# A change to a kernel

A Trainium2 kernel in raw Bass. Each change is traced through the code before it is run; then its result is given, and at the end why.

## The inputs

From the reference program:

~~~python
kernel_name = 'mk_adj_resnorm_d1_adj_r2_e34f85'
_drawn_inputs = setup_inputs
def setup_inputs(seed: int=0):
    np.random.seed(seed)
    _w = jnp.asarray
    def _rec_inputs():
        import jax
        import jax.numpy as jnp
        _gk = jax.random.key(seed)
        x = 7.22e-05 + 1 * jax.random.normal(jax.random.fold_in(_gk, 1), (8, 1024, 256), jnp.float32)
        _a = jax.random.bernoulli(jax.random.fold_in(_gk, 2), 0.00390625, (1024, 1024))
        _a = jnp.logical_or(_a, jnp.swapaxes(_a, -1, -2))
        _a = jnp.logical_or(_a, jnp.eye(1024, dtype=bool))
        _af = _a.astype(jnp.float32)
        _af = _af * jax.random.uniform(jax.random.fold_in(_gk, 3), (1024, 1024), jnp.float32, 0.05, 0.00390622)
        adj = _af
        return (x, adj)
    x, adj = _rec_inputs()
    def _L0_gnn_setup():
        import jax, jax.numpy as jnp
        import numpy as np
        B, N, D, T = (64, 128, 256, 3)
        def _lin(v, W, b):
            return jnp.einsum('...i,oi->...o', v, W) + b
        key = jax.random.key(seed)
        ks = jax.random.split(key, 12)
        s2 = 1.0 / np.sqrt(2 * D)
        s1 = 1.0 / np.sqrt(D)
        return {'x': jax.random.normal(ks[0], (B, N, D), jnp.float32), 'in_mat': jax.random.uniform(ks[1], (N, N), jnp.float32) / N, 'out_mat': jax.random.uniform(ks[2], (N, N), jnp.float32) / N, 'w3_w': jax.random.normal(ks[3], (D, 2 * D), jnp.float32) * s2, 'w3_b': jnp.zeros((D,), jnp.float32), 'u3_w': jax.random.normal(ks[4], (D, D), jnp.float32) * s1, 'u3_b': jnp.zeros((D,), jnp.float32), 'w4_w': jax.random.normal(ks[5], (D, 2 * D), jnp.float32) * s2, 'w4_b': jnp.zeros((D,), jnp.float32), 'w5_w': jax.random.normal(ks[6], (D, 2 * D), jnp.float32) * s2, 'w5_b': jnp.zeros((D,), jnp.float32), 'u5_w': jax.random.normal(ks[7], (D, D), jnp.float32) * s1, 'u5_b': jnp.zeros((D,), jnp.float32)}
    _L0_gnn_all = _L0_gnn_setup()
    _L0_gnn_in = {k: v for k, v in _L0_gnn_all.items() if k in ('w3_w', 'w3_b', 'u3_w', 'u3_b', 'w4_w', 'w4_b', 'w5_w', 'w5_b', 'u5_w', 'u5_b')}
    del _L0_gnn_all
    return {'x': x, 'adj': adj, 'L0_gnn_w3_w': _L0_gnn_in['w3_w'], 'L0_gnn_w3_b': _L0_gnn_in['w3_b'], 'L0_gnn_u3_w': _L0_gnn_in['u3_w'], 'L0_gnn_u3_b': _L0_gnn_in['u3_b'], 'L0_gnn_w4_w': _L0_gnn_in['w4_w'], 'L0_gnn_w4_b': _L0_gnn_in['w4_b'], 'L0_gnn_w5_w': _L0_gnn_in['w5_w'], 'L0_gnn_w5_b': _L0_gnn_in['w5_b'], 'L0_gnn_u5_w': _L0_gnn_in['u5_w'], 'L0_gnn_u5_b': _L0_gnn_in['u5_b']}
def setup_inputs(seed=0):
    import zlib
    import numpy as np
    out = dict(_drawn_inputs(seed))
    spreads = {'L0_gnn_w3_b': (0.0, 0.46),
     'L0_gnn_u3_b': (0.0, 0.407),
     'L0_gnn_w4_b': (0.0, 0.8),
     'L0_gnn_w5_b': (0.0, 0.1),
     'L0_gnn_u5_b': (0.0, 0.1)}
    factors = {'L0_gnn_w3_w': 2.983, 'L0_gnn_w4_w': 7.184}
    for name, (base, spread) in spreads.items():
        noise = np.random.default_rng([zlib.crc32(name.encode()), seed]).standard_normal(out[name].shape)
        drawn = base * np.exp(spread * noise) if base else spread * noise
        out[name] = jnp.asarray(drawn.astype(out[name].dtype))
    for name, factor in factors.items():
        out[name] = (out[name] * factor).astype(out[name].dtype)
    return out
~~~

## The kernel

This version passes the check below. Parts that the changes do not touch are left out, as marked.

~~~python
from contextlib import ExitStack
import concourse.bass as bass
from concourse import mybir
F32 = mybir.dt.float32
F32R = mybir.dt.float32r
ALU = mybir.AluOpType
ACT = mybir.ActivationFunctionType
P = 128
STEPS = 3
EPS = 1e-5
DMA = 16
EXCHANGE = 16 * DMA
FIRST, HOME = 16512, 17920
STREAM, S3, A12, S4 = (0, 0), (0, 1), (1, 0), (1, 1)
TILE = {"B11": 0, "T4": 0, "B21": 1, "T3": 1, "T2": 2, "T1": 3, "B22": 4}
MOVING = ((2, 3), (1, 4))
def gnn_program(nc, x, adj, w3_w, w3_b, u3_w, u3_b, w4_w, w4_b, w5_w, w5_b, u5_w, u5_b, out):
    B, N, D = x.shape
    Q, SQ = 4, 32
    KT = N // P
    DT = D // P
    CH = 512
    CHUNKS = N // CH
    TAIL = CH // P
    KC = KT // 2
    PAIRS = B // 2
    POS = 2 * STEPS
    assert CHUNKS == 2 and DT == 2 and B % 2 == 0 and N % CH == 0
    with ExitStack() as ctx:
        def sb(name, shape, dt=F32):
            return ctx.enter_context(nc.sbuf_tensor(name, shape, dt))
        def sem(name):
            return ctx.enter_context(nc.semaphore(name))
# ... lines 34 to 47 left out
        moments = sb("moments", [P, TAIL, 2])
        smalls = 4 * (P + 5 * DT + 3 * DT + 2 * KT + 6 * KT + 8 * KT + 2 * TAIL)
        large_home = sb("large_home", [P, (HOME - FIRST - smalls) // 4])
        adj_ops = sb("adj_ops", [P, 2, 2, KC, CHUNKS, CH], F32R)
        with nc.sbuf_tensor("adjT", [P, KT, CHUNKS, CH], F32) as adjT:
            pass
        adj_sums = sb("adj_sums", [P, KT, CHUNKS, CH], F32R)
        W = ("u3", "w4", "dz", "w5", "u5")
        w_hi = {w: sb(f"{w}T_hi", [P, DT, D], F32R) for w in W}
        w_lo = {w: sb(f"{w}T_lo", [P, DT, D], F32R) for w in W}
        tiles = sb("node_tiles", [P, 5, 2, CH], F32R)
        with nc.sbuf_tensor("weight_rows", [P, 4, 2 * CH], F32) as weight_rows:
            pass
        agg = sb("agg", [P, 2, 2, DT, CH], F32R)
        hT = [sb(f"hT{i}", [P, Q, DT, N // Q]) for i in range(2)]
        rbuf = sb("rbuf", [P, Q, CH])
        h_nodes = sb("h_nodes", [P, Q, DT, KT, SQ])
        x_in = sb("x_in", [P, KT, D])
        x_res = sb("x_res", [P, KT, D])
        held = sb("held", [P, 3, CH])
        saved = [nc.dram_tensor(f"saved_{q}", [P, 2, KC, CH], F32, kind="Internal").ap() for q in ("A11", "A22")]
        slot = [ctx.enter_context(nc.psum_tensor(f"slot{i}", [P, DT, CH], F32)) for i in range(4)]
        X, Z, Y = slot[0][:, 0, :], slot[0][:, 1, :], slot[1][:, 0, :]
        held_1, held_2, held_5 = (held[:, i, :] for i in range(3))
        def halves_of(t):
            return [t.rearrange("p a b -> p (a b)")[:, i * N:(i + 1) * N] for i in range(2)]
        adj_row = halves_of(rbuf[:]) + halves_of(h_nodes[:].rearrange("p i a k d -> p i (a k d)"))
        adj_row += halves_of(x_res[:]) + halves_of(hT[1][:].rearrange("p r a n -> p r (a n)"))
        w_row = {w: weight_rows[:, i, :].rearrange("p (a i) -> p a i", a=DT) for i, w in enumerate(("w3", "w4", "w5"))}
        w_row["dz"] = w_row["w3"]
        w_row["u3"] = weight_rows[:, 3, 0:CH].rearrange("p (a i) -> p a i", a=DT)
        w_row["u5"] = held[:, 0, :].rearrange("p (a i) -> p a i", a=DT)
        bias_row = held[0:5 * DT, 1, 0:P]
        A11_f, A12_f, A21_f, A22_f = (adjT[:, K * KC:(K + 1) * KC, c, :] for c in range(CHUNKS) for K in range(2))
        S2_f, S4_f, S3_f, S1_f = A11_f, A12_f, A21_f, A22_f
        S2_lo, S1_hi = (adj_sums[:, 0:KC, c, :] for c in range(CHUNKS))
        S2_hi, S1_lo = (adj_sums[:, KC:KT, c, :] for c in range(CHUNKS))
        s_adj = [sem(f"adj_row_loaded{j}") for j in range(KT)]
        s_w = sem("weights_loaded")
        s_b = sem("biases_loaded")
        s_x_half = sem("first_half_of_first_x_loaded")
        s_xin = sem("x_in_loaded")
# ... lines 90 to 96 stand in the diff
        s_ident = sem("ident_ready")
        s_half = sem("minus_half_ready")
        s_adjT = sem("adj_transposed")
        s_adj_hi = sem("adj_hi_ready")
        s_adj_lo = sem("adj_lo_ready")
        s_adj_f = sem("adj_kept_whole")
        s_row0_f = sem("adj_row0_kept_whole")
        s_S_f = sem("adj_sums_ready")
        s_S_hi = sem("adj_sums_hi_ready")
        s_S_lo = sem("adj_sums_lo_ready")
        s_wsum = sem("weight_halves_added")
        s_wdiff = sem("dz_is_w3_minus_w4")
        s_wT = sem("weights_transposed")
        s_w_hi = sem("weights_hi_ready")
        s_w_lo = sem("weights_lo_ready")
        s_bias_in = sem("bias_transposed")
        s_bias = sem("bias_ready")
        s_nat_hi = sem("first_nodes_hi_ready")
        s_nat_lo = sem("first_nodes_lo_ready")
        s_end_V = sem("last_V_done")
        s_end_cand = sem("last_candidate_ready")
        s_end_diff = sem("last_candidate_minus_h")
        s_end_step = sem("last_z_times_difference")
        s_end_zh = sem("last_z_times_h")
        s_end_kept = sem("last_h_minus_z_times_h")
        s_end_var = sem("last_moments_ready")
        s_end_eps = sem("last_var_eps_ready")
        s_end_rstd = sem("last_rstd_ready")
        s_end_h = sem("last_h_updated")
        s_end_T = sem("last_h_transposed")
        s_end_out = sem("last_rows_ready")
        s_A = sem("first_aggregate_done")
        s_P = {m: sem(f"P{m}_done") for m in range(1, 8)}
        s_S = sem("S_done")
        s_R = sem("R_done")
        s_Z = sem("Z_done")
        s_Va = sem("V_of_aggregate_done")
        s_V = sem("V_done")
        s_prep = sem("exchanged")
        s_fin = sem("final_exchanged")
        s_held1 = sem("P1_held")
        s_held2 = sem("U2_held")
        s_held5 = sem("P5_held")
        s_op_hi = {m: sem(f"{m}_hi_ready") for m in TILE}
        s_op_lo = {m: sem(f"{m}_lo_ready") for m in TILE}
        s_T = {m: sem(f"{m}_whole") for m in ("T1", "T2", "T4", "T3")}
        s_C11 = sem("C11_whole")
        s_C12 = sem("C12_whole")
        s_C22 = sem("C22_whole")
        s_C_hi = [[sem(f"C{c}{a}_hi_ready") for a in range(DT)] for c in range(CHUNKS)]
        s_C_lo = [[sem(f"C{c}{a}_lo_ready") for a in range(DT)] for c in range(CHUNKS)]
# ... lines 148 to 152 left out
        s_blocks = sem("blocks_transposed")
# ... lines 154 to 180 left out
        def natural(K, a, fresh):
            ks = slice(K * KC, (K + 1) * KC)
            return (features(x_in[:], a) if fresh else exchanged(a))[:, ks]
        def by_feature(t):
            return t.rearrange("p (k i d) -> p k i d", k=KC, i=Q)
        def operand(m, low):
            return by_feature(tiles[:, TILE[m], low, :])
# ... lines 188 to 209 left out
        def last_rows(t, c, h):
            return t[B - 1, :, :].rearrange("(t h c n) d -> h c n t d", t=TAIL, h=2, c=CHUNKS)[h][c]
# ... lines 212 to 217 left out
        def turns(eng, turn):
            turn(0, 0, first=True)
            with eng.Fori(0, PAIRS - 1) as p:
                for pos in range(1, POS):
                    turn(p, pos)
                turn(p + 1, 0)
            for pos in range(1, POS):
                turn(PAIRS - 1, pos, last=True)
        def kind(pos, first, last):
            return (pos == 0 and not first) or pos == POS - 1, pos in (0, POS - 1), not (last and pos == POS - 1)
        block = ctx.enter_context(nc.Block())
        @block.sync
        def _(sp):
# ... lines 231 to 233 left out
            def load_adj(j):
                sp.dma_start(adj_row[j], adj[j * P:(j + 1) * P, :]).then_inc(s_adj[j], DMA)
            def load_x_in(n):
                sp.dma_start(x_in[:], nat(x, n)).then_inc(s_xin, DMA)
            def load_x_res(n):
                sp.dma_start(x_res[:], nat(x, n)).then_inc(s_xres, DMA)
            def exchange_to_nodes(done, n, moved):
                for c in range(CHUNKS):
                    sp.wait_ge(done, nth(n, c))
                    for r in (2 * c, 2 * c + 1):
                        for i in range(Q):
                            sp.dma_start(h_nodes[r * SQ:(r + 1) * SQ, i, :, :, :].rearrange("p a k d -> p (a k d)"),
                                         rbuf[i * SQ:(i + 1) * SQ, r, :]).then_inc(moved, DMA)
            def exchange_to_features(i_h, blocks, n):
                for half_ in range(2):
                    sp.wait_ge(s_blocks, nth(n, half_))
                    for i in (2 * half_, 2 * half_ + 1):
                        for r in range(Q):
                            sp.dma_start(hT[i_h][i * SQ:(i + 1) * SQ, r, :, :].rearrange("p a n -> p (a n)"),
                                         blocks[r * SQ:(r + 1) * SQ, i, :]).then_inc(s_prep, DMA)
            for j in range(KC):
                load_adj(j)
            x_0 = nat(x, 0)
            sp.dma_start(x_in[:, 0:KC, :], x_0[:, 0:KC, :]).then_inc(s_x_half, DMA)
            sp.dma_start(x_in[:, KC:KT, :], x_0[:, KC:KT, :]).then_inc(s_xin, DMA)
            for j in range(KC, KT):
                load_adj(j)
            for w, src in (("w3", w3_w), ("w4", w4_w), ("w5", w5_w), ("u3", u3_w), ("u5", u5_w)):
                sp.dma_start(w_row[w], src.rearrange("(a p) i -> p a i", p=P)).then_inc(s_w, DMA)
            exchange_to_features(0, rbuf, 0)
            sp.wait_ge(s_nat_lo, 2)
            load_x_in(1)
            sp.wait_ge(s_adj_lo, 2 * KT)
            sp.dma_start(saved[0], whole_home(STREAM)).then_inc(s_A11, DMA)
            sp.dma_start(saved[1], whole_home(S4)).then_inc(s_A22, DMA)
            def turn(p, pos, first=False, last=False):
                g = POS * p + pos
                i = pos % 2
                final, fresh, prepare = kind(pos, first, last)
                n = 2 * p - 1 if pos == 0 else 2 * p
                if not first:
                    sp.wait_ge(s_A22, DMA)
# ... lines 276 to 288 stand in the diff
                    exchange_to_features(1 - i, x_res[:].rearrange("p (i k) d -> p i (k d)", i=Q), g + 1)
                elif not fresh:
                    exchange_to_nodes(s_blocks, g + 1, s_prep)
                if final and prepare:
                    sp.wait_ge(s_prep, EXCHANGE * (g + 2))
                    load_x_res(n)
                if prepare and not first:
# ... lines 296 to 304 stand in the diff
            for c in range(CHUNKS):
                sp.wait_ge(s_out, B)
                if c == 1:
                    sp.wait_ge(s_end_out, 1)
# ... lines 309 to 315 stand in the diff
            nc.gpsimd.memset(minus_half[:], -0.5).then_inc(s_half, 1)
            pool.wait_ge(s_ident0, 1)
            nc.gpsimd.affine_select(out=ident[:], in_=ident[:], compare_op=ALU.not_equal, fill=1.0, base=0,
# ... lines 319 to 326 stand in the diff
                pool.wait_ge(s_mean, m + 1)
                pool.wait_ge(s_rstd, m + 1)
                nc.gpsimd.tensor_tensor(shift[:, ks], minus_mean[:, ks], rstd[:, ks], ALU.mult).then_inc(s_shift, 1)
            def normalise_and_store(n):
                rows(n, slice(0, KT))
                pool.wait_ge(s_shift, n + 1)
                for k in range(KT):
                    row = nc.gpsimd.tensor_scalar(x_res[:, k, :], x_res[:, k, :], rstd[:, k:k + 1], shift[:, k:k + 1],
                                                  ALU.mult, ALU.add)
# ... lines 336 to 346 stand in the diff
                pool.wait_ge(s_end_eps, h + 1)
                nc.gpsimd.tensor_tensor(rstd[:, ks], var_eps[:, ks], minus_half[:, ks], ALU.pow).then_inc(s_end_rstd, 1)
        @block.tensor
        def _(pe):
            def product(ps, stationary, moving_, opens=True, closes=True, continues=False, outs=range(DT)):
                for a in outs:
                    todo = [(s, m) for k, (m_hi, m_lo) in enumerate(moving_)
                            for s, m in ((stationary(0, k, a), m_hi), (stationary(1, k, a), m_hi),
                                         (stationary(0, k, a), m_lo))]
                    for n, (s, m) in enumerate(todo):
                        last = nc.tensor.matmul(ps[:, a, :], s, m, start=opens and n == 0,
                                                stop=closes and n == len(todo) - 1, skip_group_check=continues)
                return last
            def block_product(ps, m, hi, lo, adds=False):
                node = tiles[:, TILE[m]]
                for k in range(KC):
                    cols = slice(k * P, (k + 1) * P)
                    for n, (low, mov) in enumerate(((0, hi), (1, hi), (0, lo))):
                        last = nc.tensor.matmul(ps, node[:, low, cols], mov[:, k, :], start=not adds and k == n == 0,
                                                stop=k == KC - 1 and n == 2, skip_group_check=adds)
                return last
            def weight(w):
                return lambda low, k, a: (w_hi[w], w_lo[w])[low][:, k, a * P:(a + 1) * P]
            def halves(hi, lo):
                return [(hi[:, k, :], lo[:, k, :]) for k in range(DT)]
            def aggregate(c):
                return halves(agg[:, c, 0], agg[:, c, 1])
            def half_A(c, h, ks=range(KT)):
                def cols(t):
                    return t.rearrange("p (r h n) -> p h r n", r=2, h=2)[:, h]
                for k in ks:
                    K, kt = divmod(k, KC)
                    for a in range(DT):
                        node = tiles[:, 2 * K + a, :, kt * P:(kt + 1) * P]
                        mov = adj_ops[:, K, :, kt, c, :]
                        for n, (s, m) in enumerate(((0, 0), (1, 0), (0, 1))):
                            last = nc.tensor.matmul(cols(slot[c][:, a, :]), node[:, s], cols(mov[:, m]),
                                                    start=(k == 0 and n == 0), stop=(k == KT - 1 and n == 2))
                return last
            def wake_clock(n):
                for _ in range(n):
                    nc.tensor.transpose(slot[0][:, 0, 0:P], ident[:], ident[:])
            def adj_turn(j):
                pe.wait_ge(s_adj[j], DMA)
# ... lines 391 to 411 left out
            def weights_first():
                pe.wait_ge(s_adj_f, 2 * (KT - 1))
                pe.wait_ge(s_w, 5 * DMA)
# ... lines 415 to 418 left out
            def weights_last():
                pe.wait_ge(s_w_lo, 1)
                pe.wait_ge(s_b, 5 * DMA)
# ... lines 422 to 439 left out
            def turn(p, pos, first=False, last=False):
                g = POS * p + pos
                prepare = kind(pos, first, last)[2]
                def block_products():
                    pe.wait_ge(s_cand, nth4(g - 1, 0, 0))
                    pe.wait_ge(s_A11, DMA * g)
                    pe.wait_ge(s_op_lo["B11"], g)
                    block_product(X, "B11", home(STREAM, 0), home(STREAM, 1)).then_inc(s_P[1], 1)
                    pe.wait_ge(s_cand, nth4(g - 1, 0, 1))
                    pe.wait_ge(s_op_lo["B21"], g)
# ... lines 450 to 452 left out
                    pe.wait_ge(s_op_lo["T2"], g)
                    block_product(X, "T2", S2_hi, S2_lo, adds=True).then_inc(s_P[6], 1)
                    pe.wait_ge(s_cand, nth4(g - 1, 1, 0))
                    pe.wait_ge(s_op_lo["T1"], g)
                    block_product(Y, "T1", S1_hi, S1_lo).then_inc(s_P[5], 1)
                    pe.wait_ge(s_held2, g)
                    pe.wait_ge(s_op_lo["T3"], g)
                    block_product(X, "T3", home(S3, 0), home(S3, 1), adds=True).then_inc(s_P[7], 1)
                    pe.wait_ge(s_held5, g)
                    pe.wait_ge(s_op_lo["B22"], g)
                    block_product(Y, "B22", home(S4, 0), home(S4, 1), adds=True).then_inc(s_P[3], 1)
                    pe.wait_ge(s_C22, g)
                    pe.wait_ge(s_A22, DMA * (g + 1))
                    pe.wait_ge(s_op_lo["T4"], g)
                    block_product(X, "T4", home(STREAM, 0), home(STREAM, 1), adds=True).then_inc(s_P[4], 1)
                def do_first_R(c):
                    pe.wait_ge(s_w_lo, 3)
                    pe.wait_ge(s_bias_in, 1)
                    pe.wait_ge(s_C_lo[c][0], 1)
                    pe.wait_ge(s_C_lo[c][1], 1)
# ... lines 473 to 476 left out
                def do_R(c):
# ... lines 478 to 481 left out
                    pe.wait_ge(s_C_lo[c][0], g + 1)
                    pe.wait_ge(s_C_lo[c][1], g + 1)
# ... lines 484 to 504 left out
                if first:
# ... lines 506 to 538 left out
        def _(act):
            def copy(dst, src):
                return nc.scalar.activation(dst, src, ACT.Copy)
# ... lines 542 to 555 left out
            def first_nodes_hi(K, loaded):
                act.wait_ge(loaded, DMA)
# ... lines 558 to 567 left out
            first_nodes_hi(1, s_xin)
# ... lines 569 to 580 left out
            def turn(p, pos, first=False, last=False):
                g = POS * p + pos
                i = pos % 2
                final, fresh, prepare = kind(pos, first, last)
                n = 2 * p - 1 if pos == 0 else 2 * p
# ... lines 586 to 589 left out
                def r(c):
                    act.wait_ge(s_R, nth(g, c))
                    if first:
                        act.wait_ge(s_prep, EXCHANGE)
                    elif final:
                        act.wait_ge(s_fin, EXCHANGE * (n + 1))
                    else:
                        act.wait_ge(s_prep, EXCHANGE * (g + 2))
# ... lines 598 to 623 left out
                def tile_of_S_free(c):
                    if first:
# ... lines 626 to 628 left out
                def B11_hi():
                    if first:
# ... lines 631 to 633 left out
                    if fresh:
                        act.wait_ge(s_xin, DMA * (2 * p + (2 if pos == 0 else 3)))
                    else:
                        act.wait_ge(s_prep, EXCHANGE * (g + 2))
                    copy(operand("B11", 0), natural(0, 0, fresh)).then_inc(s_op_hi["B11"], 1)
                def T1_T2_hi():
                    tile_of_S_free(0)
                    act.wait_ge(s_T["T1"], g + 1)
                    copy(tiles[:, TILE["T1"], 0, :], held_1).then_inc(s_op_hi["T1"], 1)
                    act.wait_ge(s_T["T2"], g + 1)
                    copy(tiles[:, TILE["T2"], 0, :], held_2).then_inc(s_op_hi["T2"], 1)
                def B21_B22_hi():
                    tile_of_S_free(1)
                    copy(operand("B21", 0), natural(1, 0, fresh)).then_inc(s_op_hi["B21"], 1)
                    copy(operand("B22", 0), natural(1, 1, fresh)).then_inc(s_op_hi["B22"], 1)
                def first_half():
                    for c in range(CHUNKS):
# ... lines 651 to 653 left out
                        if c == 0:
                            weight_hi(2, 3, ("u5",))
                            copy(bias_in[:].rearrange("p b a -> p (b a)"), slot[2][:, 1, 0:5 * DT]
                                 ).then_inc(s_bias_in, 1)
                            act.wait_ge(s_A, 2)
                            act.wait_ge(s_prep, EXCHANGE)
# ... lines 660 to 664 left out
                def S4_S1_hi():
                    act.wait_ge(s_A22, DMA)
                    act.wait_ge(s_S_f, 4)
                    copy(home(S4, 0), S4_f).then_inc(s_S_hi, 1)
                    act.wait_ge(s_S_lo, 1)
                    copy(S1_hi, S1_f).then_inc(s_S_hi, 1)
                def S2_hi_():
                    act.wait_ge(s_S_lo, 2)
                    copy(S2_hi, S2_f).then_inc(s_S_hi, 1)
                def half():
                    act.wait_ge(s_P[1], g)
                    act.wait_ge(s_op_lo["T1"], g)
                    act.wait_ge(s_T["T2"], g)
                    copy(held_1, X).then_inc(s_held1, 1)
                    act.wait_ge(s_T["T4"], g)
                    copy(tiles[:, TILE["T4"], 0, :], held_5).then_inc(s_op_hi["T4"], 1)
                    act.wait_ge(s_P[2], g)
                    act.wait_ge(s_T["T3"], g)
                    copy(tiles[:, TILE["T3"], 0, :], held_2).then_inc(s_op_hi["T3"], 1)
                    act.wait_ge(s_P[6], g)
                    act.wait_ge(s_op_lo["T3"], g)
                    copy(held_2, X).then_inc(s_held2, 1)
                    if pos in (0, 1):
                        act.wait_ge(s_prep, EXCHANGE * (g + 1))
                    else:
                        act.wait_ge(s_h, nth(g - 2, 0))
                    h_hi(0)
                    act.wait_ge(s_C11, g)
                    C_hi(0, 0, Z)
                    act.wait_ge(s_P[5], g)
                    act.wait_ge(s_op_lo["T4"], g)
                    copy(held_5, Y).then_inc(s_held5, 1)
                    act.wait_ge(s_P[7], g)
                    if pos not in (0, 1):
                        act.wait_ge(s_h, nth(g - 2, 1))
                    h_hi(1)
                    act.wait_ge(s_C22, g)
                    C_hi(1, 1, held_5)
                    act.wait_ge(s_C12, g)
                    C_hi(0, 1, Y)
                    act.wait_ge(s_P[4], g)
                    C_hi(1, 0, X)
                if first:
                    first_half()
                else:
# ... lines 710 to 716 stand in the diff
                    r(1)
                    S2_hi_()
                    z(0)
                    rh_hi(0)
                    B11_hi()
# ... lines 722 to 727 stand in the diff
                    rh_hi(0)
                if prepare:
                    z(1)
                    rh_hi(1)
                    for c in range(CHUNKS):
                        act.wait_ge(s_V, nth(g, c))
                        for a in range(DT):
                            candidate(c, a).then_inc(s_cand, 1)
                else:
                    rh_hi(0)
                    r(1)
                    rh_hi(1)
                    z(0)
                    last_candidate(0)
                    z(1)
                    last_candidate(1)
            turns(act, turn)
            normalise(B - 1, x_in, range(TAIL))
            act.wait_ge(s_end_out, 1)
            act.dma_start(last_rows(out, 1, 1), last_tiles(1, 1)).then_inc(s_end_stored, DMA)
        @block.vector
        def _(dve):
            def lo(dst, src, hi):
                return nc.vector.tensor_tensor(dst, src, hi.bitcast(F32), ALU.subtract)
            def add(dst, one, other):
                return nc.vector.tensor_tensor(dst, one, other, ALU.add)
            def sub(dst, one, other):
                return nc.vector.tensor_tensor(dst, one, other, ALU.subtract)
            def adj_lo(j):
                for h in range(2):
                    dve.wait_ge(s_adj_hi, 2 * j + h + 1)
                    lo(first_columns(1, j, h), turned(j, h), first_columns(0, j, h)).then_inc(s_adj_lo, 1)
            def by_blocks(t):
                return t.rearrange("p (b d) -> p b d", d=SQ)
            def blocks_of_x(half_, blocks):
                x_v = x_in[:].rearrange("p k (a i d) -> p i a k d", a=DT, i=Q)
                out_v = blocks.rearrange("p i (a k q) -> p i a k q", a=DT, k=KT)
                for i in (2 * half_, 2 * half_ + 1):
                    t = nc.vector.transpose(out_v[:, i], x_v[:, i])
                t.then_inc(s_blocks, 1)
            def blocks_of_h(i, c, g, done):
# ... lines 769 to 791 left out
            dve.wait_ge(s_w, 5 * DMA)
# ... lines 793 to 795 left out
            sub(w_row["dz"][:, :, 0:D], w_row["w3"][:, :, 0:D], w_row["w4"][:, :, 0:D]).then_inc(s_wdiff, 1)
            def weight_lo(s, n, ws):
# ... lines 798 to 801 left out
                last.then_inc(s_w_lo, 1)
# ... lines 803 to 808 left out
            sub(S3_f, A11_f, A21_f).then_inc(s_S_f, 1)
            def update(g, i, c):
                h, cand = chunk(i, c), like_h(gates(c))
                dve.wait_ge(s_cand, nth4(g, c, 1))
                sub(cand, cand, h).then_inc(s_diff, 1)
# ... lines 814 to 818 left out
            def last_kept():
                h = chunk(1, 1)
                dve.wait_ge(s_z, nth(POS * PAIRS - 1, 1))
                dve.wait_ge(s_rh_lo, nth4(POS * PAIRS - 1, 1, 1))
                nc.vector.tensor_tensor(like_h(gates(1)), like_h(slot[3][:]), h, ALU.mult).then_inc(s_end_zh, 1)
                dve.wait_ge(s_end_zh, 1)
                sub(h, h, like_h(gates(1))).then_inc(s_end_kept, 1)
            def update_last(c):
                i = 1
                for a in range(DT):
# ... lines 829 to 831 left out
                    if c == 0:
                        sub(cand, cand, hT[i][:, 2 * c:2 * c + 2, a, :]).then_inc(s_end_diff, 1)
                        dve.wait_ge(s_z, nth(POS * PAIRS - 1, c))
# ... lines 835 to 839 left out
            def last_residual(c):
                ps = slot[2 - 2 * c]
                for h in range(2):
                    rows = x_in[:, c * TAIL + 2 * h:c * TAIL + 2 * h + 2, :].rearrange("p k d -> p (k d)")
                    dve.wait_ge(s_end_T, nth(c, h))
                    add(rows, rows, ps[:, h, :]).then_inc(s_res, 1)
                dve.wait_ge(s_res, DT * (B - 1) + nth(c, 1))
            def residual(n):
                dve.wait_ge(s_xres, DMA * (n + 1))
                dve.wait_ge(s_fin, EXCHANGE * (n + 1))
                for a in range(DT):
                    add(features(x_res, a), features(x_res, a), exchanged(a)).then_inc(s_res, 1)
            def statistics(t, rows):
                for k in rows:
                    nc.vector.bn_stats(stats[:, k, :], t[:, k, :]).then_inc(s_stat, 1)
            def variances(m, rows, stats_before):
                ks = slice(rows[0], rows[-1] + 1)
                dve.wait_ge(s_stat, stats_before + len(rows))
                add(mean2[:, ks], stats[:, ks, 1], stats[:, ks, 4]).then_inc(s_halves, 1)
                sub(dev[:, ks], stats[:, ks, 1], stats[:, ks, 4]).then_inc(s_halves, 1)
                add(sum_sq[:, ks], stats[:, ks, 2], stats[:, ks, 5]).then_inc(s_halves, 1)
                dve.wait_ge(s_halves, 3 * m + 3)
                nc.vector.tensor_scalar(minus_mean[:, ks], mean2[:, ks], -0.5, None, ALU.mult).then_inc(s_mean, 1)
                nc.vector.scalar_tensor_tensor(sq_dev[:, ks], dev[:, ks], 0.25, dev[:, ks], ALU.mult,
                                               ALU.mult).then_inc(s_sq, 1)
                dve.wait_ge(s_sq, m + 1)
                nc.vector.scalar_tensor_tensor(var_eps[:, ks], sum_sq[:, ks], 1.0 / D, sq_dev[:, ks], ALU.mult,
                                               ALU.add).then_inc(s_var0, 1)
                dve.wait_ge(s_var0, m + 1)
                nc.vector.tensor_scalar(var_eps[:, ks], var_eps[:, ks], EPS, None, ALU.add).then_inc(s_var, 1)
            def turn(p, pos, first=False, last=False):
                g = POS * p + pos
                i = pos % 2
                final, fresh, prepare = kind(pos, first, last)
                n = 2 * p - 1 if pos == 0 else 2 * p
                def C_lo(c, a, src):
                    dve.wait_ge(s_C_hi[c][a], g + 1)
                    lo(agg[:, c, 1, a, :], src, agg[:, c, 0, a, :]).then_inc(s_C_lo[c][a], 1)
                def h_lo(c):
                    dve.wait_ge(s_h_hi, nth(g, c))
                    lo(like_h(moving(c, 1)), chunk(i, c), like_h(moving(c, 0))).then_inc(s_h_lo, 1)
                def late_lo(m, whole):
                    dve.wait_ge(s_op_hi[m], g)
                    lo(tiles[:, TILE[m], 1, :], whole, tiles[:, TILE[m], 0, :]).then_inc(s_op_lo[m], 1)
# ... lines 884 to 890 stand in the diff
                def first_half():
                    C_lo(0, 0, slot[0][:, 0, :])
                    C_lo(0, 1, slot[0][:, 1, :])
                    weight_lo(2, 3, ("u5",))
                    dve.wait_ge(s_bias_in, 1)
                    for k, (a, b) in enumerate(((0, 1), (2, 1), (3, 4))):
                        add(bias[:, k, :], bias_in[:, a, :], bias_in[:, b, :]).then_inc(s_bias, 1)
                    dve.wait_ge(s_S_f, 2)
                    sub(S2_f, S1_f, A11_f).then_inc(s_S_f, 1)
                    dve.wait_ge(s_S_f, 3)
                    sub(S4_f, A12_f, S2_f).then_inc(s_S_f, 1)
                    h_lo(0)
                    C_lo(1, 0, slot[1][:, 0, :])
                    C_lo(1, 1, slot[1][:, 1, :])
                    h_lo(1)
                    dve.wait_ge(s_S_hi, 1)
                    lo(home(S3, 1), S3_f, home(S3, 0)).then_inc(s_S_lo, 1)
                def S4_lo():
                    dve.wait_ge(s_S_hi, 2)
                    lo(home(S4, 1), S4_f, home(S4, 0)).then_inc(s_S_lo, 1)
                def S1_lo_():
                    dve.wait_ge(s_S_hi, 3)
                    lo(S1_lo, S1_f, S1_hi).then_inc(s_S_lo, 1)
                def S2_lo_():
                    dve.wait_ge(s_S_hi, 4)
                    lo(S2_lo, S2_f, S2_hi).then_inc(s_S_lo, 1)
                def half():
                    dve.wait_ge(s_prep, EXCHANGE * (g + 1))
                    done = s_fblocks if final else s_blocks
                    blocks_of_h(1 - i, 0, g - 1, done)
                    update(g - 1, 1 - i, 1)
                    late_lo("T3", held_2)
                    blocks_of_h(1 - i, 1, g - 1, done)
                    dve.wait_ge(s_held1, g)
                    add(Z, Z, held_1).then_inc(s_C11, 1)
                    late_lo("T4", held_5)
                    C_lo(0, 0, Z)
                    dve.wait_ge(s_P[5], g)
                    h_lo(0)
                    dve.wait_ge(s_P[7], g)
                    dve.wait_ge(s_held5, g)
                    add(held_5, X, held_5).then_inc(s_C22, 1)
                    if pos == 0 or (pos == POS - 2 and not last):
                        blocks_of_next_x()
                    dve.wait_ge(s_P[3], g)
                    dve.wait_ge(s_held2, g)
                    add(Y, held_2, Y).then_inc(s_C12, 1)
                    h_lo(1)
# ... lines 939 to 966 stand in the diff
                    dve.wait_ge(s_r, nth(g, c))
                    nc.vector.tensor_tensor(like_h(gates(c)), like_h(gates(c)), chunk(i, c), ALU.mult).then_inc(s_rh, 1)
                def rh_lo(c):
                    for k in range(DT):
                        dve.wait_ge(s_rh_hi, nth4(g, c, k))
                        lo(rh_part(c, 1, not prepare)[:, k, :], gates(c)[:, k, :], rh_part(c, 0, not prepare)[:, k, :]
                           ).then_inc(s_rh_lo, 1)
                if first:
                    first_half()
# ... lines 976 to 982 stand in the diff
                    node_operand_lo("B11", natural(0, 0, fresh))
                    node_operand_lo("B21", natural(1, 0, fresh))
                    rh_lo(1)
                    node_operand_lo("T2", by_feature(held_2))
# ... lines 987 to 1001 stand in the diff
                        dve.wait_ge(s_res, nth(n, 1))
                        statistics(x_res, range(KT))
                        variances(n, range(KT), KT * n)
                    if pos == 0:
                        residual(n)
                    rh_lo(0)
                    if pos == 0:
                        dve.wait_ge(s_res, nth(n, 1))
                        statistics(x_res, range(KT))
                    rh_lo(1)
                    if pos == 0:
                        variances(n, range(KT), KT * n)
                    update(g, i, 0)
                else:
                    residual(n)
                    rh(0)
                    dve.wait_ge(s_res, nth(n, 1))
                    rh_lo(0)
                    statistics(x_res, range(KT))
                    rh(1)
                    rh_lo(1)
                    variances(n, range(KT), KT * n)
            turns(dve, turn)
            update_last(0)
            last_kept()
            dve.wait_ge(s_xin, DMA * (B + 2 * CHUNKS))
            last_residual(0)
            statistics(x_in, range(TAIL))
            dve.wait_ge(s_shift, B - 1)
            variances(B - 1, range(TAIL), KT * (B - 1))
            update_last(1)
            last_residual(1)
            for h in range(2):
                ks = range(TAIL + 2 * h, TAIL + 2 * h + 2)
                statistics(x_in, ks)
                for k in ks:
                    dve.wait_ge(s_stat, KT * (B - 1) + k + 1)
                    nc.vector.bn_aggr(moments[:, k - TAIL, :], stats[:, k, :]).then_inc(s_end_var, 1)
                dve.wait_ge(s_end_var, 2 * h + 2)
                nc.vector.tensor_scalar(var_eps[:, ks[0]:ks[1] + 1], moments[:, 2 * h:2 * h + 2, 1], EPS, None, ALU.add
                                        ).then_inc(s_end_eps, 1)
            for h in range(2):
                dve.wait_ge(s_end_rstd, h + 1)
                for k in range(2 * h, 2 * h + 2):
                    row = nc.vector.tensor_scalar(x_in[:, TAIL + k, :], x_in[:, TAIL + k, :], moments[:, k, 0:1],
                                                  rstd[:, TAIL + k:TAIL + k + 1], ALU.subtract, ALU.mult)
            row.then_inc(s_end_out, 1)
_INS = ["x", "adj"] + [f"L0_gnn_{n}" for n in ("w3_w", "w3_b", "u3_w", "u3_b", "w4_w", "w4_b", "w5_w", "w5_b", "u5_w", "u5_b")]
# ... lines 1050 to 1062 left out
~~~

## The check

Each version is built for the chip and then run in the instruction-level simulator with its race detector on. The run must end, and the outputs must be finite and agree with the reference within bounds. A version can fail by a data race, a semaphore race, a deadlock, NaN or inf, wrong values, a read of memory that it has not written, or a refusal by the build. The simulator fills memory that was never written with NaN and refuses most reads of bytes that still belong to an earlier tile. The race detector takes semaphore waits and drains, with what follows from them, as order. Queue order serves between TensorE's matmuls and transposes, except in the row-tile case below; on another engine it does not order a compute instruction's write after an earlier compute instruction's read, whatever the distance. It also counts as data races, when nothing orders them, two engines on one PSUM bank and 32-partition quadrant, reads included; two matmuls from different row tiles of one tiling mode into one bank and quadrant; and two Pool instructions in which different Q7 cores both read or both write the same 16 partitions, the cores being counted from each operand's start partition. A wait on an engine's compute instruction covers its earlier compute instructions. Most reads of SBUF or PSUM bytes last written under another tensor's name are refused, padding included.

## Change 1, to the kernel above

~~~diff
--- before.py
+++ after.py
@@ -90,7 +90,6 @@
         s_xres = sem("x_res_loaded")
         s_stored = sem("stored")
         s_end_stored = sem("last_rows_stored")
-        s_res_free = sem("x_res_free")
         s_A11 = sem("A11_saved_or_loaded")
         s_A22 = sem("A22_saved_or_loaded")
         s_ident0 = sem("ident_zeroed")
@@ -276,13 +275,16 @@
                     sp.wait_ge(s_P[1], g)
                     sp.dma_start(whole_home(STREAM), saved[1]).then_inc(s_A22, DMA)
                 if last and pos == 1:
+                    sp.wait_ge(s_T["T3"], g)
                     sp.wait_ge(s_op_lo["B22"], g)
                     for c in range(CHUNKS):
                         for h in range(2):
                             sp.dma_start(last_tiles(c, h), last_rows(x, c, h)).then_inc(s_xin, DMA)
                 if not prepare:
-                    sp.wait_ge(s_res_free, n + 1)
+                    sp.wait_ge(s_stored, DMA * (n + 1))
                     load_x_res(n)
+                if not first:
+                    sp.wait_ge(s_T["T3"], g)
                 if final:
                     exchange_to_nodes(s_fblocks, n, s_fin)
                 if fresh and prepare:
@@ -296,9 +298,11 @@
                     sp.wait_ge(s_P[4], g)
                     sp.dma_start(whole_home(STREAM), saved[0]).then_inc(s_A11, DMA)
                 if pos == 1 and not last:
+                    sp.wait_ge(s_T["T3"], g)
                     sp.wait_ge(s_op_lo["B22"], g)
                     load_x_in(2 * p + 2)
                 if pos == POS - 1 and not last:
+                    sp.wait_ge(s_T["T3"], g + 1)
                     sp.wait_ge(s_op_lo["B22"], g + 1)
                     load_x_in(2 * p + 3)
             turns(sp, turn)
@@ -309,7 +313,7 @@
                 for h in range(2 - c):
                     sp.dma_start(last_rows(out, c, h), last_tiles(c, h)).then_inc(s_end_stored, DMA)
             sp.wait_ge(s_end_stored, DMA * 2 * CHUNKS)
-            sp.wait_ge(s_stored, DMA * (B - 1))
+            sp.wait_ge(s_stored, DMA * B)
         @block.gpsimd
         def _(pool):
             nc.gpsimd.memset(ident[:], 0.0).then_inc(s_ident0, 1)
@@ -319,8 +323,10 @@
                                     pattern=[[-1, P]], channel_multiplier=1).then_inc(s_ident, 1)
             for i, b in enumerate((w3_b, u3_b, w4_b, w5_b, u5_b)):
                 pool.dma_start(bias_row[i * DT:(i + 1) * DT, :], b.rearrange("(a p) -> a p", p=P)).then_inc(s_b, DMA)
-            nc.gpsimd.memset(large_home[:], 0.0).then_inc(s_res_free, 1)
+            pool.dma_start(large_home[0:DT, 0:KT], w3_b.rearrange("(a p) -> a p", p=P)[:, 0:KT]).then_inc(s_stored, DMA)
             pool.wait_ge(s_half, 1)
+            def sub(dst, one, other):
+                return nc.gpsimd.tensor_tensor(dst, one, other, ALU.subtract)
             def rows(m, ks):
                 pool.wait_ge(s_var, m + 1)
                 nc.gpsimd.tensor_tensor(rstd[:, ks], var_eps[:, ks], minus_half[:, ks], ALU.pow).then_inc(s_rstd, 1)
@@ -336,11 +342,34 @@
                 row.then_inc(s_out, 1)
                 pool.wait_ge(s_out, n + 1)
                 pool.dma_start(out[n, :, :].rearrange("(k p) d -> p k d", p=P), x_res[:]).then_inc(s_stored, DMA)
-                if n < B - 2:
-                    pool.wait_ge(s_stored, DMA * (n + 1))
-                    nc.gpsimd.memset(large_home[:], 0.0).then_inc(s_res_free, 1)
-            for n in range(B - 1):
-                normalise_and_store(n)
+            def sums_of_nodes(g, fresh):
+                if g == 0:
+                    pool.wait_ge(s_w_lo, 3)
+                    pool.wait_ge(s_bias_in, 1)
+                else:
+                    pool.wait_ge(s_C11, g)
+                if fresh:
+                    pool.wait_ge(s_xin, DMA * (2 * (g // POS) + (2 if g % POS == 0 else 3)))
+                else:
+                    pool.wait_ge(s_prep, EXCHANGE * (g + 2))
+                sub(by_feature(held_1), natural(0, 1, fresh), natural(0, 0, fresh)).then_inc(s_T["T1"], 1)
+                pool.wait_ge(s_T["T1"], g + 1)
+                if g:
+                    pool.wait_ge(s_C12, g)
+                sub(by_feature(held_2), natural(1, 1, fresh), by_feature(held_1)).then_inc(s_T["T2"], 1)
+                pool.wait_ge(s_T["T2"], g + 1)
+                if g:
+                    pool.wait_ge(s_C_lo[1][1], g + 1)
+                sub(by_feature(held_5), natural(1, 0, fresh), by_feature(held_2)).then_inc(s_T["T4"], 1)
+                pool.wait_ge(s_T["T4"], g + 1)
+                pool.wait_ge(s_op_lo["T2"], g + 1)
+                sub(by_feature(held_2), natural(1, 1, fresh), natural(0, 1, fresh)).then_inc(s_T["T3"], 1)
+            for g in range(POS * PAIRS):
+                p, pos = divmod(g, POS)
+                if g < POS * PAIRS - 1:
+                    sums_of_nodes(g, pos in (0, POS - 1))
+                if g and pos in (0, POS - 1):
+                    normalise_and_store(2 * p - 1 if pos == 0 else 2 * p)
             rows(B - 1, slice(0, TAIL))
             for h in range(2):
                 ks = slice(TAIL + 2 * h, TAIL + 2 * h + 2)
@@ -710,7 +739,6 @@
                     half()
                 if prepare and not first:
                     B11_hi()
-                    T1_T2_hi()
                 r(0)
                 if first:
                     S4_S1_hi()
@@ -722,6 +750,7 @@
                     B21_B22_hi()
                     T1_T2_hi()
                 elif prepare:
+                    T1_T2_hi()
                     B21_B22_hi()
                     r(1)
                     z(0)
@@ -884,7 +913,7 @@
                 def blocks_of_next_x():
                     dve.wait_ge(s_xin, DMA * (2 * p + (2 if pos == 0 else 3)))
                     if not first:
-                        dve.wait_ge(s_res_free, n + 1)
+                        dve.wait_ge(s_stored, DMA * (n + 1))
                     blocks = x_res[:].rearrange("p (i k) d -> p i (k d)", i=Q)
                     blocks_of_x(0, blocks)
                     blocks_of_x(1, blocks)
@@ -939,28 +968,14 @@
                     C_lo(1, 1, held_5)
                     C_lo(0, 1, Y)
                     C_lo(1, 0, X)
-                def sums_of_nodes():
-                    if fresh:
-                        dve.wait_ge(s_xin, DMA * (2 * p + (2 if pos == 0 else 3)))
-                    else:
-                        dve.wait_ge(s_prep, EXCHANGE * (g + 2))
-                    sub(by_feature(held_1), natural(0, 1, fresh), natural(0, 0, fresh)).then_inc(s_T["T1"], 1)
-                    dve.wait_ge(s_T["T1"], g + 1)
-                    sub(by_feature(held_2), natural(1, 1, fresh), by_feature(held_1)).then_inc(s_T["T2"], 1)
-                    dve.wait_ge(s_T["T2"], g + 1)
-                    sub(by_feature(held_5), natural(1, 0, fresh), by_feature(held_2)).then_inc(s_T["T4"], 1)
                 def node_operand_lo(m, whole):
                     dve.wait_ge(s_op_hi[m], g + 1)
                     lo(operand(m, 1), whole, operand(m, 0)).then_inc(s_op_lo[m], 1)
-                def early_lo():
+                def B11_lo():
                     node_operand_lo("B11", natural(0, 0, fresh))
+                def other_lo():
                     node_operand_lo("T1", by_feature(held_1))
                     node_operand_lo("T2", by_feature(held_2))
-                def T3_sum():
-                    dve.wait_ge(s_op_lo["T2"], g + 1)
-                    sub(by_feature(held_2), natural(1, 1, fresh), natural(0, 1, fresh)).then_inc(s_T["T3"], 1)
-                def late_node_lo():
-                    T3_sum()
                     node_operand_lo("B21", natural(1, 0, fresh))
                     node_operand_lo("B22", natural(1, 1, fresh))
                 def rh(c):
@@ -976,7 +991,6 @@
                     blocks_of_next_x()
                     rh(0)
                     S4_lo()
-                    sums_of_nodes()
                     rh(1)
                     S1_lo_()
                     rh_lo(0)
@@ -987,15 +1001,13 @@
                     S2_lo_()
                     node_operand_lo("T1", by_feature(held_1))
                     node_operand_lo("B22", natural(1, 1, fresh))
-                    T3_sum()
                     update(g, i, 0)
                     return
                 half()
                 if prepare:
-                    sums_of_nodes()
-                    early_lo()
+                    B11_lo()
                     rh(0)
-                    late_node_lo()
+                    other_lo()
                     rh(1)
                     if pos == POS - 1:
                         residual(n)
~~~

### Trace

1. Hunks in order.
 - `s_res_free` is dropped.
 - SP: `s_T["T3"]` waits before the `last_tiles` loads, before the exchanges of every turn but the first, and before both `load_x_in` calls. `load_x_res` now waits on `s_stored`.
 - The closing wait becomes `DMA * B`.
 - Pool: the `large_home` memset becomes a DMA of `w3_b` that increments `s_stored`. A local `sub` appears. `sums_of_nodes` moves to Pool over `held_1`, `held_2`, `held_5`, and its loop interleaves `normalise_and_store`.
 - ACT: `T1_T2_hi` moves after `r(0)`.
 - DVE: `blocks_of_next_x` waits on `s_stored`. The sums and `T3_sum` leave, and the lo order is regrouped.

2. Does the small DMA fit and stay legal? `smalls` is 4*(128+10+6+16+48+64+8) = 1120 bytes, and HOME-FIRST is 1408, so `large_home` has 288 bytes, 72 columns. The destination `[0:2, 0:8]` fits, and the source is `[2, 128][:, 0:8]` of a 256-element bias. There is no cast. No printed line reads `large_home`.

3. `s_stored` counts with B=8. The dummy gives 16, and stores 0 to 6 bring it to 128, which equals the closing `DMA * B`. The wait for image n is `DMA * (n + 1)`: n=0 needs 16 (the dummy), n=1 needs 32 (store 0), and n=6 needs 112 (stores 0 to 5).

4. Can two increments of `s_stored` be in flight and blur a wait? The Trainium skill's DMA page warns of exactly that. Store 0 needs variances of image 0, hence `residual(0)`, hence `load_x_res(0)` on SP at g=5. That follows the exchange of blocks that DVE wrote at g=4 after `dve.wait_ge(s_stored, DMA * (n + 1))` with n=0, so the dummy has landed. Store 1 likewise follows the DVE wait for 32 in turn 6. Store 6 follows SP's wait for 112. One DMA is in flight at a time.

5. x_res reuse: the store reads `x_res`. The next writer is `blocks_of_next_x` at pos 0 or 4, or `load_x_res(6)`. At g=10, n=2 waits 48, and store 1 (issued by Pool at g=6) is counted. Nothing writes without the full count.

6. `held_1` written by Pool at g. Its readers before that are the C11 add on DVE, ordered by `pool.wait_ge(s_C11, g)`, and the older T1 hi/lo. The T1 lo is an earlier DVE instruction, covered by the C11 increment, and T1 hi precedes T1 lo. The previous T2 sub on Pool read `held_1` too, and `pool.wait_ge(s_T["T2"], g + 1)` in that turn closed it.

7. `held_2`: the T2 sub waits `s_C12` g, the last reader `add(Y, held_2, Y)`. `late_lo("T3")` is earlier on DVE. The T4 sub reads `held_2`, and the T3 sub overwrites it after `s_T["T4"]` g+1 and `s_op_lo["T2"]` g+1, the latter covering ACT's hi too. All three readers are covered. Queue order on Pool would not have been enough, and it is not relied on.

8. `held_5`: the last readers are `C_hi(1, 1, held_5)` and `C_lo(1, 1, held_5)`. `C_lo` in turn g raises the count to g+1, since turn 0 raised it to 1 in `first_half`. `pool.wait_ge(s_C_lo[1][1], g + 1)` is therefore exact, and `C_lo` itself waits for `C_hi`.

9. Start-up, g=0: `held_1` is `w_row["u5"]`, and `held_2` carries `bias_row`. Is either still read? `s_w_lo` 3 comes from `weight_lo(2, 3, ("u5",))`, whose operand is the transposed u5, so PE has read the rows. `s_bias_in` 1 follows ACT's read of the transposed bias in `slot[2]`. The transposing lines are left out, but these results need them done. x_in: `s_xin` 32 means `load_x_in(1)` landed.

10. Read-after-write on Pool: T2 reads `held_1` after `s_T["T1"]`, and T4 reads `held_2` after `s_T["T2"]`. All operands start at partition 0, so the Q7 split is the same. All are SBUF fp32 with at most three free dimensions. Pool touches no PSUM here.

11. The moved reads of `x_in` and `h_nodes` against their DMA overwrites. Turn 1 SP waits T3≥1, so sums(0) has read `x_in`, then `load_x_in(2)`. Turn 5 waits T3≥6 before `load_x_in(3)`, after sums(5). On the last pair, pos 1 is g=19 and waits T3≥19, covering the last fresh sums(18). `h_nodes` is rewritten in turn g only after T3≥g. At g=23 that is 23, and Pool makes exactly 23 sums (g<23).

12. DVE lost its own `s_prep`/`s_xin` wait with the sums. Does `B11_lo` read early? `node_operand_lo` waits `s_op_hi["B11"]` g+1, and ACT's `B11_hi` waited on that same load. The later natural reads follow in DVE order behind it. ACT's `B21_B22_hi` comes after `B11_hi`.

13. ACT's half now meets Pool as producer. `copy(held_1, X)` waits `s_T["T2"]` g, so Pool's read of `held_1` has ended. `copy(held_2, X)` follows `s_op_lo["T3"]` g, which follows the T3 write, itself after T4's read. `copy(held_5, Y)` follows `s_op_lo["T4"]`.

14. Deadlock over the new order? Middle turn g=6:
 - Pool at g=5 runs sums(5), whose T3 needs DVE's `other_lo` of turn 5. DVE reaches that after `rh(0)`, and ACT gives `r(0)` before `T1_T2_hi`.
 - Then normalise(0) needs variances(0), late in DVE turn 5. Those need SP's `load_x_res(0)`, which precedes SP's T3≥6 wait.
 - Store 0 then frees DVE's turn-6 `blocks_of_next_x`. C11 for 6 is made before that call, and Pool is not needed for it beyond T3 and T4 of turn 5. normalise(1) comes after sums(6) and before sums(7), and it needs only turn-6 work.
 - At g=23 Pool skips the sums and normalises image 6.

 No cycle forms.

15. ACT move: `T1_T2_hi` still runs `tile_of_S_free(0)` and the T1/T2 waits, only later. The non-first body of `tile_of_S_free` is left out, but postponing the write cannot weaken it. The DVE order T1, T2, B21, B22 matches ACT's. PE waits for T2, T1 and B22 in the next turn. In turn 0 ACT gives B21, B22, T1, T2, while DVE asks B21, T2, T1, B22. `update` no longer waits on anything of T3.

16. Pool's `rstd` and `shift` are rewritten in the next normalise. Their readers, the eight row operations, were waited for through `s_out` n+1, so dropping the memset loses no order.

17. Weighing: no fault found. The riskiest new access is Pool's write of `held_5` while ACT and DVE split C22 from it, closed by `pool.wait_ge(s_C_lo[1][1], g + 1)`. Next is the shared `s_stored`, closed by the chain of step 4. Residual doubt lies in the left-out lines (transposes of held rows, `last_tiles`). The forecast is a pass.

Verdict before the run: it passes the check (chance of passing: 86 in 100).

### Result

The version passed the check.

## Why change 1 passed

A near version failed with a data race:

~~~text
RaceCondition: Single-core race (core 0)
WRITE(h_nodes) without proper synchronization with prior op READ(h_nodes) which is Pool instruction #22, but this WRITE is only synchronized with Pool instructions through #20. The current op is SDMA packets on HWDGE queue of SP (qSPDynamicHW) engines 0,1,2,3,4,5,6,7,8,9,10,11,12,13,14,15 (#70 on engine 0).
Prior Instruction I-564 :  PL TensorTensor wait:S[T2_lo_ready]>=2 out=[dt.float32@held_set+512:[[1536, 128], [1, 512]]] in=[dt.float32@h_nodes_set+384:[[2048, 128], [32, 4], [512, 4], [1, 32]], dt.float32@h_nodes_set+256:[[2048, 128], [32, 4], [512, 4], [1, 32]]] op=AluOpType.subtract  update:S[T3_whole]++1
[cut]
~~~

From that version to this one:

~~~diff
--- before.py
+++ after.py
@@ -276,4 +276,5 @@
                     sp.dma_start(whole_home(STREAM), saved[1]).then_inc(s_A22, DMA)
                 if last and pos == 1:
+                    sp.wait_ge(s_T["T3"], g)
                     sp.wait_ge(s_op_lo["B22"], g)
                     for c in range(CHUNKS):
@@ -283,4 +284,6 @@
                     sp.wait_ge(s_stored, DMA * (n + 1))
                     load_x_res(n)
+                if not first:
+                    sp.wait_ge(s_T["T3"], g)
                 if final:
                     exchange_to_nodes(s_fblocks, n, s_fin)
@@ -296,7 +299,9 @@
                     sp.dma_start(whole_home(STREAM), saved[0]).then_inc(s_A11, DMA)
                 if pos == 1 and not last:
+                    sp.wait_ge(s_T["T3"], g)
                     sp.wait_ge(s_op_lo["B22"], g)
                     load_x_in(2 * p + 2)
                 if pos == POS - 1 and not last:
+                    sp.wait_ge(s_T["T3"], g + 1)
                     sp.wait_ge(s_op_lo["B22"], g + 1)
                     load_x_in(2 * p + 3)
~~~

Moving the sums from DVE to Pool takes away an order that came free. In the kernel before the change the last sum ran on DVE, in `late_node_lo` in every turn that prepares a next one except turn 0. The next turn's `blocks_of_h` stood behind it on that engine, so SP's wait on its semaphore covered the sum's reads of `h_nodes`.

With the sum on Pool, `exchange_to_nodes` could overwrite `h_nodes` too soon. In `half`, `blocks_of_h(1 - i, 0, g - 1, done)` comes before `late_lo("T3", held_2)`, so the first chunk's signal carries no news of T3. The second chunk's does.

The line that keeps it right is `if not first: sp.wait_ge(s_T["T3"], g)` ahead of both exchanges. The near version lacks it. Its message names the T3 sum waiting `T2_lo_ready>=2`, which is g=1, reading `h_nodes`, and an SP write known only to be after Pool #20. That write is likely the exchange of turn 2, and #20 likely the T2 sum. There the added wait asks for T3≥2, exactly that sum.

The deciding rule is from the stated check: a wait on an engine's compute instruction covers its earlier compute instructions, not its later ones, so a DMA that overwrites what a compute instruction reads needs waits or drains, with what follows from them, that reach the last read. `s_stored` stays unambiguous because each DMA on it is issued after the previous one's full count.

The trace in hindsight. The forecast was right. Step 11 decided it: "`h_nodes` is rewritten in turn g only after T3≥g", with T3 counted to 23 and 23 sums. It did not show that the chunk 0 signal alone would miss T3, and step 17 ranked `held_5` as riskiest, though the near run broke at `h_nodes`. Step 9 rested on the left-out transposes of the u5 and bias rows, and step 15 on the left-out body of `tile_of_S_free`. The pass settles both doubts for the simulator, along with the one about `last_tiles`. A chip was not run.

To carry over. When reads move to another engine, find every DMA that overwrites their source and check that its wait reaches the last moved read; a signal from the old engine covers them only where that engine has by then itself waited for them, directly or through another engine.
